# A change to a kernel

A Trainium2 kernel in raw Bass. Each change is traced through the code before it is run; then its result is given, and at the end why.

## The inputs

From the reference program:

~~~python
kernel_name = 'mk_sandwich_d1_jaxref_r4_b49a8e'
~~~

The reference program's inputs, by name, type and shape:

~~~text
L0_attn_input_tensor: float32 [8, 1024, 256]
L0_attn_Wx: float32 [512, 256]
L0_attn_Wz: float32 [512, 256]
L0_attn_conv_w: float32 [512, 1, 4]
L0_attn_conv_b: float32 [512]
L0_attn_Wb: float32 [512, 512]
L0_attn_Wc: float32 [512, 512]
L0_attn_Wdt: float32 [8, 512]
L0_attn_b_dt: float32 [8]
L0_attn_log_a: float32 [8]
L0_attn_d_param: float32 [8]
L0_attn_gn_w: float32 [512]
L0_attn_gn_b: float32 [512]
L0_attn_Wout: float32 [256, 512]
L0_ffn_w1: float32 [1024, 256]
L0_ffn_b1: float32 [1024]
L0_ffn_w2: float32 [256, 1024]
L0_ffn_b2: float32 [256]
~~~

## The kernel

This version passes the check below. Parts that the changes do not touch are left out, as marked.

~~~python
from contextlib import ExitStack
import concourse.bass as bass
from concourse import mybir
F32 = mybir.dt.float32
F16 = mybir.dt.float16
# ... lines 6 to 11 stand in the diff
TAPS = 4
FF = 1024
EPS = 1e-5
BLK = 512
NJ = T // BLK
NQ = BLK // P
KD = D // P
KI = INNER // P
HP = P // HD
KF = FF // P
HALO = TAPS - 1
# ... lines 23 to 31 stand in the diff
    def ago(self, n):
        return Batch(self.b, self.d - n)
# ... lines 34 to 42 left out
class Signal:
    def __init__(self, sem, each, step=1):
        self.sem, self.each, self.step = sem, each, step
    def count(self, t, n):
        return Count(self.sem, t.b, self.each * self.step, ((t.d + 1) * self.each + n) * self.step)
    def prime(self, eng):
        eng.sem_inc(self.sem, self.each * self.step)
# ... lines 50 to 53 left out
        for n, key in enumerate(keys):
# ... lines 55 to 57 left out
        self.read = {}
    def bank(self, key):
        return self.tensors[self.place[key][0]]
    def full_sem(self, key):
        return self.full_sems[self.place[key][0]]
    def full(self, t, key):
        k, m = self.place[key]
        if self.freed is not None:
            return Count(self.full_sems[k], 0, 0, self.once[k] + m + 1)
        return Count(self.full_sems[k], t.b, self.each[k], self.once[k] + (t.d + 1) * self.each[k] + m + 1)
    def empty(self, t, key):
        k, m = self.place[key]
        if m == 0 and self.freed is not None:
            return self.freed[k]
        of = self.last_use(k) if m == 0 else [x for x in self.keys if self.place[x] == (k, m - 1)][0]
        signal, n = self.read[of]
        if t is None:
            return signal, n
        return signal.count(t.ago(1) if m == 0 else t, n)
# ... lines 77 to 81 left out
def turn_steps(first, last):
    def own(*keys):
        return [("own", *k) for k in keys]
    def tail(*keys):
        return [("tail", *k) for k in keys]
    steps = []
    for j in range(NJ):
# ... lines 89 to 97 left out
        else:
            steps += own(("xi", 1, 0), ("xi", 1, 1), ("turn", 0, NQ - 1), ("conv", 1, 0), ("head_stat", 0, 1))
            steps += own(("xi", 1, 2), ("conv", 1, 1), ("xi", 1, 3), ("silu_table",), ("z", 1, 0), ("z_in", 1, 0))
            steps += own(("silu", 1, 0), ("conv", 1, 2), ("z", 1, 1), ("z_in", 1, 1), ("silu", 1, 1), ("xs", 1, 0))
            steps += own(("conv", 1, 3), ("z", 1, 2), ("z_in", 1, 2), ("silu", 1, 2), ("xs", 1, 1))
            steps += own(("z", 1, 3), ("z_in", 1, 3), ("silu", 1, 3), ("xs", 1, 2), ("xs", 1, 3))
# ... lines 104 to 118 stand in the diff
        steps += own(("head_stat", j, 0)) + tail(("end_add", j))
    return [s for s in steps if not (first and s[0] == "tail") and not (last and s[0] == "next")]
def first_norm():
    return [("own", "in_stat", 0), ("own", "in_norm", 0)]
def last_tail():
    def hidden(j, first, end):
        return [("H", j, f) for f in range(first, end)]
    steps = [("turn", NJ - 1, NQ - 1), ("head_stat", NJ - 1, 1), ("gn_sum",), ("gn_mean",), ("gn_root",), ("gn_fold",)]
# ... lines 127 to 133 left out
def mamba_sandwich_kernel(nc, x, Wx, Wz, conv_w, conv_b, Wb, Wc, Wdt, b_dt, log_a, d_param, gn_w, gn_b,
                          Wout, w1, b1, w2, b2, out):
    ctx = ExitStack()
    with ctx:
        def sb(name, shape, dt=F32):
            return ctx.enter_context(nc.sbuf_tensor(name, shape, dt))
        def sem(name):
# ... lines 141 to 152 stand in the diff
        WcT = [sb(f"WcT{i}", [P, KI, HEADS * NS], F16) for i in range(2)]
        WdtT = [sb(f"WdtT{i}", [P, KI, HEADS], F16) for i in range(2)]
        WoutT = sb("WoutT", [P, KI, D])
        sign1T = sb("sign1T", [P, KD, FF], F16)
# ... lines 157 to 167 left out
        skip = sb("skip", [P, KI])
# ... lines 169 to 174 left out
        xi = sb("xi", [P, KI, HALO + BLK])
# ... lines 176 to 180 left out
        BT = sb("BT", [P, KI, BLK])
        CT = sb("CT", [P, KI, BLK])
        def small(name, dt=F32):
            return sb(name, [P, NQ, HEADS], dt)
        v_dt, abs_v, exp_v, one_e, e_back, e_rest, log_u = (small(n) for n in (
            "v_dt", "abs_v", "exp_v", "one_e", "e_back", "e_rest", "log_u"))
# ... lines 187 to 196 stand in the diff
        bt = [sb(f"bt{r}", [P, HEADS * NS]) for r in range(2)]
        yk = [sb(f"yk{r}", [P, HEADS, HD]) for r in range(2)]
        state = sb("state", [P, KI, P])
        LNS = ("in", "mid", "ff", "end")
# ... lines 201 to 228 left out
        before = [("Wx", k) for k in range(KD)] + [("Wz", k) for k in range(KD)]
        before += [("Wb", k) for k in range(KI)] + [("Wc", k) for k in range(KI)] + [("Wdt", 0)]
        before += [("Wout", k) for k in range(KI // 2)]
# ... lines 232 to 238 stand in the diff
                return [*heads_of[0], ("X", *at), ("Bt", *at), *heads_of[1]]
            if kind == "carry":
                return [("YI", *at), ("St", *at)]
            if kind == "back":
                return [("Y", *at)]
            if kind == "uT":
                return [("uT", *at, k) for k in range(KD)]
            return {"turn": [("YT", *at)], "gn_mean": [("gn",)]}.get(kind, [])
        own_keys, tail_keys, in_keys = [], [], []
        for who, kind, *at in turn_steps(False, False):
# ... lines 249 to 256 stand in the diff
        IN = BANKS - 1
        setup = Ring(psum[:IN], full_sems[:IN], before, [0] * IN, freed=[None] * IN)
# ... lines 259 to 271 left out
        def full(t, key):
            return ring_of(t, key).full(t, key)
        def empty(t, key):
            return ring_of(t, key).empty(t, key)
        def bank(t, key):
            return ring_of(t, key).bank(key)
        def full_sem(t, key):
# ... lines 279 to 284 stand in the diff
        dve_set = sem("dve_set")
        low_set = sem("low_set")
        wide_set = sem("wide_set")
        alpha2_read = sem("alpha2_read")
        a_exp = sem("a_exp")
        stats_seen = sem("stats_seen")
        state_seen = sem("state_seen")
        decay_seen = sem("decay_seen")
        NCH = NJ * NQ
        x_in = [Signal(sem(f"x_in{j}"), 1, step=16) for j in range(NJ)]
        u_in = [Signal(sem(f"u_in{j}"), 1, step=16) for j in range(NJ)]
        stored = [Signal(sem(f"stored{j}"), 1, step=16) for j in range(NJ)]
# ... lines 297 to 299 left out
        ln_rstd = {w: Signal(sem(f"ln_rstd_{w}"), NJ) for w in LNS}
        xn_made = Signal(sem("xn_made"), NJ * NQ)
        xh_hi = Signal(sem("xh_hi"), NJ * KD)
        xh_lo = Signal(sem("xh_lo"), NJ * KD)
        halo = Signal(sem("halo"), NJ)
        xi_out = Signal(sem("xi_out"), NJ * KI)
        tap_out = Signal(sem("tap_out"), NJ * KI)
        conv_out = Signal(sem("conv_out"), NJ * KI * (TAPS - 1))
        xs_out = Signal(sem("xs_out"), NJ * KI)
        z_read = Signal(sem("z_read"), NJ * KI)
        zs_out = Signal(sem("zs_out"), KI)
        sh_hi = Signal(sem("sh_hi"), NJ * KI)
# ... lines 312 to 325 stand in the diff
        xdt_out = Signal(sem("xdt_out"), NCH)
        xdw_out = Signal(sem("xdw_out"), NCH)
        bt_out = Signal(sem("bt_out"), NCH)
        yk_part = Signal(sem("yk_part"), NCH)
        yk_out = Signal(sem("yk_out"), NCH)
        st_zero = Signal(sem("st_zero"), 1)
        st_scaled = Signal(sem("st_scaled"), NCH)
        st_out = Signal(sem("st_out"), NCH * HP)
        yT_out = Signal(sem("yT_out"), NCH)
        gn_st = Signal(sem("gn_st"), NJ * 2 * KI)
        gn_mo = Signal(sem("gn_mo"), KI)
        gn_step = Signal(sem("gn_step"), 8)
        gn_rs = Signal(sem("gn_rs"), 1)
        yn_out = Signal(sem("yn_out"), NJ * 2 * KI)
        g_out = Signal(sem("g_out"), KI)
        g_late = Signal(sem("g_late"), (2 * NJ - 1) * KI)
        mid_out = Signal(sem("mid_out"), NJ * NQ)
        u_out = Signal(sem("u_out"), NJ * NQ)
        un_out = Signal(sem("un_out"), NJ * NQ)
        uh_hi = Signal(sem("uh_hi"), NJ * KD)
        uh_lo = Signal(sem("uh_lo"), NJ * KD)
        hf_out = Signal(sem("hf_out"), NJ * KF)
# ... lines 348 to 350 left out
        y2_out = Signal(sem("y2_out"), NJ * NQ // 2)
        y2_norm = Signal(sem("y2_norm"), NJ * NQ)
        o_out = Signal(sem("o_out"), NJ * NQ)
        def ffn_buffer(t, j):
            return xn if isinstance(t.b, int) and (t.b + t.d, j) == (NB - 1, NJ - 1) else y2
# ... lines 356 to 361 stand in the diff
        def per_head(ap):
# ... lines 363 to 372 stand in the diff
            m = (n - 2) % NCH
            return (t.ago(1) if n < 2 else t), m // NQ, m % NQ
# ... lines 375 to 377 left out
        read = {("gn",): (gn_step, 3)}
        for j in range(NJ):
            for k in range(KD):
                read[("xT", j, k)] = xh_lo, j * KD + k + 1
                read[("uT", j, k)] = uh_lo, j * KD + k + 1
            for c in range(KI):
# ... lines 384 to 389 stand in the diff
                for name, signal in (("X", xdt_out), ("Bt", bt_out), ("YI", yk_part), ("Y", yk_out), ("YT", yT_out)):
                    read[(name, j, q)] = signal, n + 1
                read[("St", j, q)] = st_out, (n + 1) * HP
# ... lines 393 to 409 left out
            run([("own", "xT", 0, k) for k in range(KD)] + turn_steps(True, False), 0, handlers)
# ... lines 411 to 416 left out
        def _(sp):
# ... lines 418 to 471 left out
            for j in range(NJ):
# ... lines 473 to 497 stand in the diff
                def step(t, j):
                    pool.wait_ge(*ln_eps[w].count(t, j + 1))
                    pool.tensor_tensor(rstd[w][:, :], var_eps[w][:, :], power[:, 0:NQ], ALU.pow)\
                        .then_inc(ln_rstd[w].sem, 1)
                return step
            def head_root(t):
                pool.wait_ge(*gn_step.count(t, 5))
                pool.tensor_tensor(gn_rstd[:, :], gn_var[:, :], power[:, 0:KI], ALU.pow).then_inc(gn_rs.sem, 1)
# ... lines 506 to 515 left out
            def add_middle(t, j):
                for i in range(NQ):
                    pool.wait_ge(*y2_norm.count(t, j * NQ + i + 1))
                    pool.tensor_tensor(u[j][:, i, :], u[j][:, i, :], ffn_buffer(t, j)[:, i, :], ALU.add)\
                        .then_inc(o_out.sem, 1)
            def gate(t, j, m):
                n = 2 * j + m
                for c in range(KI if n else 0):
# ... lines 524 to 537 stand in the diff
                    pool.wait_ge(*full(t.ago(1), ("YI", NJ - 1, NQ - 1)))
                    pool.wait_ge(*st_out.count(t.ago(1), NCH * HP))
                    pool.sem_inc(state_seen, 1)
                    pool.memset(state[:, :, :], 0.0).then_inc(st_zero.sem, 1)
                for g in range(HP):
                    pool.wait_ge(*seg_exp.count(t, n * HP + g + 1))
                    pool.sem_inc(decay_seen, 1)
                    pool.affine_select(out=mt[n % 2][:, g], in_=mt[n % 2][:, g], compare_op=ALU.is_ge, fill=0.0, base=0,
                                       pattern=[[0, KI], [1, P]], channel_multiplier=-1).then_inc(decay_masked.sem, 1)
                pool.wait_ge(*xdt_out.count(t, n + 1))
                if q == 0:
                    pool.wait_ge(*decays_out.count(t, j + 1))
                s, sj, sq = two_before(t, n)
                pool.wait_ge(*full(s, ("St", sj, sq)))
                pool.tensor_tensor(xdw[n % 2][:, :, :], xdt[n % 2][:, :, :], per_head(decays[:, 1, q, :]), ALU.mult)\
                    .then_inc(xdw_out.sem, 1)
            def carry(t, j, q):
                n = ch(j, q)
                pool.wait_ge(*full(t, ("YI", j, q)))
                if n == 0:
                    pool.wait_ge(*st_zero.count(t, 1))
                else:
                    pool.wait_ge(*st_out.count(t, n * HP))
                st = state[:, :, :].rearrange("p c (g n) -> p (c g) n", g=HP)
                pool.tensor_tensor(st, st, per_head(decays[:, 2, q, :]), ALU.mult).then_inc(st_scaled.sem, 1)
            handlers = {
# ... lines 564 to 577 stand in the diff
                nc.scalar.activation(dst, setup.bank(key)[:, :], ACT.Copy, scale=SW).then_inc(w_split, 1)
# ... lines 579 to 597 left out
            for k in range(KD):
                for m in range(2):
                    act.wait_ge(*setup.full(None, ("w1", k, m)))
                    nc.scalar.activation(sign1T[:, k, m * 512:(m + 1) * 512], setup.bank(("w1", k, m))[:, :],
# ... lines 602 to 608 stand in the diff
            def input_high(t, j, k):
                s, sj = before_block(t, j)
                act.wait_ge(*full(t, ("xT", j, k)))
                act.wait_ge(*full(s, ("z", sj, KI - 1)))
                nc.scalar.activation(xh[0][:, k, :], bank(t, ("xT", j, k))[:, :], ACT.Copy).then_inc(xh_hi.sem, 1)
# ... lines 614 to 660 left out
            def step_log(t, j):
                act.wait_ge(*dt_step.count(t, j * DT + 3))
                nc.scalar.activation(log_u[:, :, :], one_e[:, :, :], ACT.Ln).then_inc(dt_act.sem, 1)
            def skip_term(t, j):
                act.wait_ge(*xs_out.count(t, (j + 1) * KI))
                act.wait_ge(*full(t.ago(1), ("Wo", j, NQ // 2 - 1)))
                for c in range(KI):
                    nc.scalar.activation(yT[:, c, j * BLK:(j + 1) * BLK], xs[:, c, :], ACT.Copy,
                                         scale=skip[:, c:c + 1]).then_inc(skip_out.sem, 1)
            def project_c(t, j, c):
                s, sj = before_block(t, j)
                for need in latest(full(t, ("C", j, c)), full(s, ("YI", sj, NQ - 1))):
# ... lines 673 to 678 stand in the diff
                act.wait_ge(*st_scaled.count(s, (sj + 1) * NQ))
                act.wait_ge(*yk_part.count(s, (sj + 1) * NQ))
                nc.scalar.activation(decays[:, :, :, :].rearrange("p a q h -> p (a q h)"),
                                     bank(t, ("sums", j))[:, 0:3 * NQ * HEADS], ACT.Exp).then_inc(decays_out.sem, 1)
            def front(t, j, q):
                n = ch(j, q)
                s, sj, sq = two_before(t, n)
# ... lines 686 to 689 left out
                                         bank(t, ("seg", j, q, g))[:, :], ACT.Exp).then_inc(seg_exp.sem, 1)
                act.wait_ge(*full(t, ("Bt", j, q)))
                nc.scalar.activation(bt[n % 2][:, :], bank(t, ("Bt", j, q))[:, :], ACT.Copy).then_inc(bt_out.sem, 1)
            def carry(t, j, q):
                n = ch(j, q)
                s, sj, sq = two_before(t, n)
# ... lines 696 to 709 left out
            def middle_high(t, j):
                s, sj = before_block(t, j)
                for k in range(KD):
                    for need in latest(full(t, ("uT", j, k)), full(s, ("H", sj, KF - 1))):
                        act.wait_ge(*need)
                    nc.scalar.activation(uh[0][:, k, :], bank(t, ("uT", j, k))[:, :], ACT.Copy).then_inc(uh_hi.sem, 1)
            def hidden(t, j, f):
                act.wait_ge(*full(t, ("H", j, f)))
                act.wait_ge(*hh_lo.count(t, j * KF + f - 1))
                nc.scalar.activation(hf[f % 2][:, :], bank(t, ("H", j, f))[:, :], ACT.Gelu,
                                     bias=b1_col[:, f:f + 1], scale=alpha1[:, f:f + 1]).then_inc(hf_out.sem, 1)
# ... lines 721 to 732 stand in the diff
                for i in range(NQ):
# ... lines 734 to 736 left out
                dve.sem_inc(stats_seen, 1)
# ... lines 738 to 758 left out
                nc.vector.tensor_tensor(xh[1][:, k, :], bank(t, ("xT", j, k))[:, :], xh[0][:, k, :],
                                        ALU.subtract).then_inc(xh_lo.sem, 1)
# ... lines 761 to 782 left out
            def step_mid(t, j):
# ... lines 784 to 791 left out
            def step_out(t, j):
                s = j * DT
                dve.wait_ge(*dt_act.count(t, j * 2 + 2))
                nc.vector.scalar_tensor_tensor(out=dt_raw[:, :, :], in0=v_dt[:, :, :], scalar=0.0, in1=log_u[:, :, :],
                                               op0=ALU.max, op1=ALU.add).then_inc(dt_step.sem, 1)
                dve.wait_ge(*dt_step.count(t, s + 6))
                nc.vector.tensor_tensor(dt_t[:, :, :], dt_raw[:, :, :], e_rest[:, :, :], ALU.add).then_inc(dt_step.sem, 1)
                dve.wait_ge(*dt_step.count(t, s + 7))
                nc.vector.tensor_tensor(da_raw[:, :, :], dt_t[:, :, :], a_row[:, None, :].to_broadcast([P, NQ, HEADS]),
                                        ALU.mult).then_inc(da_seen.sem, 1)
# ... lines 802 to 812 stand in the diff
                    dve.wait_ge(*need)
                if j == 0:
# ... lines 815 to 828 stand in the diff
                s, sj, sq = two_before(t, n)
                for need in latest(full(t, ("X", j, q)), full(s, ("Y", sj, sq))):
                    dve.wait_ge(*need)
                dve.wait_ge(*xdw_out.count(s, ch(sj, sq) + 1))
                nc.vector.tensor_tensor(xdt[r][:, :, :], heads(bank(t, ("X", j, q))[:, :]), per_head(dt_t[:, q, :]),
                                        ALU.mult).then_inc(xdt_out.sem, 1)
                for g in range(HP):
                    dve.wait_ge(*full(t, ("S", j, q, g)))
                    dve.wait_ge(*decay_masked.count(t, n * HP + g + 1))
                    v = mt[r][:, g].rearrange("p c t -> p (c t)")
                    nc.vector.tensor_tensor(v, bank(t, ("S", j, q, g))[:, :], v, ALU.mult).then_inc(mt_out.sem, 1)
            def carry(t, j, q):
                n = ch(j, q)
                dve.wait_ge(*full(t, ("St", j, q)))
                dve.wait_ge(*st_scaled.count(t, n + 1))
# ... lines 844 to 849 left out
            def back(t, j, q):
# ... lines 851 to 855 left out
            def turn(t, j, q):
# ... lines 857 to 919 left out
                    nc.vector.tensor_tensor(uh[1][:, k, :], bank(t, ("uT", j, k))[:, :], uh[0][:, k, :],
                                            ALU.subtract).then_inc(uh_lo.sem, 1)
# ... lines 922 to 947 left out
            def back_and_ffn(t, j, m):
                back(t, j, m)
                ffn_out(t.ago(1), j, m)
# ... lines 951 to 961 stand in the diff
                w, k = halves[key[0]], key[1]
# ... lines 963 to 967 left out
            nc.vector.scalar_tensor_tensor(out=WdtT[1][:, :, :], in0=setup.bank(("Wdt", 0))[:, 0:KI * HEADS]
                                           .rearrange("p (k h) -> p k h", k=KI), scalar=SW, in1=WdtT[0][:, :, :],
                                           op0=ALU.mult, op1=ALU.subtract).then_inc(low_set, 1)
# ... lines 971 to 977 stand in the diff
            dve.wait_ge(arrived["vectors"], 16 * VECTORS)
            nc.vector.tensor_scalar(last_tap[:, :], taps[:, :, TAPS - 1], 1.0 / SW, None, ALU.mult).then_inc(dve_set, 1)
# ... lines 980 to 982 left out
            nc.vector.tensor_scalar(a_row[:, :], a_row[:, :], -1.0, None, ALU.mult).then_inc(dve_set, 1)
            dve.wait_ge(arrived["w1"], 16)
            nc.vector.tensor_reduce(alpha1[:, :], w1_in, AX_X, ALU.add, apply_absolute_value=True).then_inc(dve_set, 1)
            dve.wait_ge(dve_set, 4)
            nc.vector.tensor_scalar(alpha1[:, :], alpha1[:, :], 1.0 / D, None, ALU.mult).then_inc(dve_set, 1)
# ... lines 988 to 998 stand in the diff
                    pe.wait_ge(*setup.empty(None, key))
                for n, part in enumerate(parts):
                    rows, w = part.shape[0], setup.bank(key)
                    mm = nc.tensor.transpose(w[:, n * rows:(n + 1) * rows], part, ident[0:rows, 0:rows])
                mm.then_inc(setup.full_sem(key), 1)
# ... lines 1004 to 1061 left out
            def step_size(t, j):
# ... lines 1063 to 1066 left out
                for q in range(NQ):
                    for a, (k, i, h) in enumerate(terms):
                        mm = nc.tensor.matmul(bank(t, key)[:, q * HEADS:(q + 1) * HEADS], sh[h][:, k, cols(q)],
                                              WdtT[i][:, k, :], start=(a == 0), stop=(a == len(terms) - 1))
                mm.then_inc(full_sem(t, key), 1)
            def project_b(t, j, c):
                first = (lambda k: sh_lo.count(t, j * KI + k + 1)) if c == 0 else None
# ... lines 1074 to 1099 stand in the diff
                        pe.wait_ge(*need)
                    for c in range(KI):
                        mm = nc.tensor.transpose(bank(t, key)[:, cols(c)], src[:, c, cols(q)], ident[:, :])
                    mm.then_inc(full_sem(t, key), 1)
                for g in range(HP):
# ... lines 1105 to 1107 left out
                    for c in range(KI):
                        mm = nc.tensor.matmul(bank(t, key)[:, cols(c)], BT[rows, c, cols(q)], CT[rows, c, cols(q)],
                                              start=True, stop=True)
                    mm.then_inc(full_sem(t, key), 1)
            def carry(t, j, q):
# ... lines 1113 to 1117 left out
                for c in range(KI):
                    mm = nc.tensor.matmul(bank(t, key)[:, cols(c)], CT[:, c, cols(q)], state[:, c, :],
# ... lines 1120 to 1183 left out
            def ffn_products(t, j, m):
                key = ("O", j, m)
                pe.wait_ge(*empty(t, key))
                for i in (2 * m, 2 * m + 1):
                    terms = [(f, p) for f in range(KF) for p in range(2)]
                    for a, (f, p) in enumerate(terms):
                        if i == p == 0:
                            pe.wait_ge(*hh_lo.count(t, j * KF + f + 1))
                        mm = nc.tensor.matmul(bank(t, key)[:, (i % 2) * D:(i % 2 + 1) * D], hh[p][:, f, cols(i)],
# ... lines 1193 to 1199 left out
            def back_and_ffn(t, j, m):
# ... lines 1201 to 1203 left out
                    next(others)
                for _ in others:
# ... lines 1206 to 1212 stand in the diff
        "L0_attn_Wc", "L0_attn_Wdt", "L0_attn_b_dt", "L0_attn_log_a", "L0_attn_d_param", "L0_attn_gn_w",
        "L0_attn_gn_b", "L0_attn_Wout", "L0_ffn_w1", "L0_ffn_b1", "L0_ffn_w2", "L0_ffn_b2"]
# ... lines 1215 to 1229 left out
~~~

## The check

Each version is built for the chip and then run in the instruction-level simulator with its race detector on. The run must end, and the outputs must be finite and agree with the reference within bounds. A version can fail by a data race, a semaphore race, a deadlock, NaN or inf, wrong values, a read of memory that it has not written, or a refusal by the build. The simulator fills memory that was never written with NaN and refuses most reads of bytes that still belong to an earlier tile. The race detector takes semaphore waits and drains, with what follows from them, as order. Queue order serves between TensorE's matmuls and transposes, except in the row-tile case below; on another engine it does not order a compute instruction's write after an earlier compute instruction's read, whatever the distance. It also counts as data races, when nothing orders them, two engines on one PSUM bank and 32-partition quadrant, reads included; two matmuls from different row tiles of one tiling mode into one bank and quadrant; and two Pool instructions in which different Q7 cores both read or both write the same 16 partitions, the cores being counted from each operand's start partition. A wait on an engine's compute instruction covers its earlier compute instructions. Most reads of SBUF or PSUM bytes last written under another tensor's name are refused, padding included.

## Change 1, to the kernel above

~~~diff
--- before.py
+++ after.py
@@ -6,6 +6,7 @@
 ALU = mybir.AluOpType
 ACT = mybir.ActivationFunctionType
 AX_X = mybir.AxisListType.X
+AX_XY = mybir.AxisListType.XY
 P = 128
 NB, T, D = 8, 1024, 256
 INNER, HEADS, HD, NS = 512, 8, 64, 64
@@ -23,9 +24,11 @@
 SW = 256.0
 SX = 256.0
 SG = 64.0
-DECAY_FLOOR = -10000.0
+DECAY_FLOOR = -110.0
 BANKS = 8
 OWN_BANKS = 5
+PARTS = P // (NQ * HEADS)
+HALF = P // 2
 class Batch:
     def __init__(self, b, d=0):
         self.b, self.d = b, d
@@ -104,15 +107,15 @@
             steps += tail(("Wo", 1, 0), ("Wo", 1, 1))
         steps += tail(("mid_stat", j)) + own(("B", j, 0), ("dt", j), ("log", j))
         steps += tail(("mid_norm", j)) + own(("B", j, 1), ("decay", j)) + tail(("ff_stat", j), ("gelu_table",))
-        steps += own(("B", j, 2), ("seg", j, 0)) + tail(("ff_norm", j)) + own(("B", j, 3), ("seg", j, 1))
+        steps += own(("B", j, 2)) + tail(("ff_norm", j)) + own(("B", j, 3))
         steps += tail(("gate", 1, 0), ("gate", 1, 1)) if j == 0 else []
-        steps += own(("C", j, 0)) + tail(("uT", j)) + own(("skip", j), ("C", j, 1)) + tail(("H", j, 0), ("H", j, 1))
+        steps += own(("C", j, 0), ("cums", j)) + tail(("uT", j)) + own(("skip", j), ("C", j, 1)) + tail(("H", j, 0), ("H", j, 1))
         steps += own(("C", j, 2)) + tail(("H", j, 2), ("H", j, 3)) + own(("C", j, 3)) + tail(("H", j, 4), ("H", j, 5))
         steps += own(("sums", j)) + tail(("H", j, 6), ("H", j, 7)) + own(("decays", j))
         who, nj = ("next", 0) if j else ("own", 1)
         both = [[("own", "back" if first else "back+O", j, m)] for m in range(2)]
-        steps += own(("front", j, 0), ("seg", j, 2), ("front", j, 1), ("carry", j, 0)) + both[0]
-        steps += own(("front", j, 2), ("seg", j, 3), ("carry", j, 1)) + [(who, "in_stat", nj)] + both[1]
+        steps += own(("front", j, 0), ("front", j, 1), ("carry", j, 0)) + both[0]
+        steps += own(("front", j, 2), ("carry", j, 1)) + [(who, "in_stat", nj)] + both[1]
         steps += own(("turn", j, 0)) + [(who, "in_norm", nj)] + own(("front", j, 3)) + [(who, "xT", nj, 0)]
         steps += tail(("end_stat", j)) + own(("carry", j, 2), ("back", j, 2), ("turn", j, 1)) + [(who, "xT", nj, 1)]
         steps += tail(("end_root", j), ("end_norm", j)) + own(("carry", j, 3), ("turn", j, 2), ("back", j, 3))
@@ -141,12 +144,15 @@
             return ctx.enter_context(nc.semaphore(name))
         ident = sb("ident", [P, P])
         upto = sb("upto", [P, P])
-        upto_h = sb("upto_h", [P, P], F16)
         after = sb("after", [P, P])
-        after_h = sb("after_h", [P, P], F16)
         ones = sb("ones", [P, P])
         head_mean = sb("head_mean", [P, P])
         power = sb("power", [P, 4])
+        of_head = sb("of_head", [P, HEADS])
+        of_chunk = sb("of_chunk", [P, NQ])
+        minus_low = sb("minus_low", [P, 1])
+        head_mask = sb("head_mask", [P, HP, KI, P], F16)
+        chunk_mask = sb("chunk_mask", [P, NQ, P], F16)
         WxT = [sb(f"WxT{i}", [P, KD, INNER], F16) for i in range(2)]
         WzT = [sb(f"WzT{i}", [P, KD, INNER], F16) for i in range(2)]
         WbT = [sb(f"WbT{i}", [P, KI, HEADS * NS], F16) for i in range(2)]
@@ -187,10 +193,13 @@
         dt_raw = small("dt_raw")
         dt_t = small("dt_t")
         da_raw = small("da_raw")
-        da = small("da")
-        da_hi, da_lo = small("da_hi", F16), small("da_lo", F16)
+        da_wide = sb("da_wide", [P, PARTS, NQ * HEADS])
+        da = da_wide[:, 0, :]
         decays = sb("decays", [P, 3, NQ, HEADS])
-        seg = [[sb(f"seg{i}{r}", [P, HP, KI, P], F16) for r in range(2)] for i in range(2)]
+        cum_hi = sb("cum_hi", [P, P], F16)
+        cum = sb("cum", [P, P], F16)
+        of_source = sb("of_source", [P, NQ, P], F16)
+        of_target = sb("of_target", [P, HP, KI, P], F16)
         mt = [sb(f"mt{r}", [P, HP, KI, P]) for r in range(2)]
         xdt = [sb(f"xdt{r}", [P, HEADS, HD]) for r in range(2)]
         xdw = [sb(f"xdw{r}", [P, HEADS, HD]) for r in range(2)]
@@ -232,7 +241,7 @@
         before += [("w2", f) for f in range(KF // 2)] + [("w1", k, m) for k in range(KD) for m in range(2)]
         before += [("alpha2", 0)]
         def uses(kind, *at):
-            if kind in ("xT", "xi", "z", "B", "C", "dt", "sums", "Wo", "H", "O"):
+            if kind in ("xT", "xi", "z", "B", "C", "dt", "cums", "sums", "Wo", "H", "O"):
                 return [(kind, *at)]
             if kind == "front":
                 heads_of = [[(name, *at, g) for g in range(HP)] for name in ("seg", "S")]
@@ -249,8 +258,8 @@
             if kind == "back+O":
                 own_keys += uses("back", *at)
                 who, kind = "tail", "O"
-            (tail_keys if who == "tail" else in_keys if kind in ("xT", "sums") else own_keys).extend(uses(kind, *at))
-        in_keys.sort(key=lambda key: (key[1], key[0] == "sums", key))
+            (tail_keys if who == "tail" else in_keys if kind in ("xT", "cums", "sums") else own_keys).extend(uses(kind, *at))
+        in_keys.sort(key=lambda key: (key[1], ("xT", "cums", "sums").index(key[0]), key))
         last_keys = [key for _, kind, *at in last_tail() for key in uses(kind, *at)]
         full_sems = [sem(f"bank_full{k}") for k in range(BANKS)]
         psum = [ctx.enter_context(nc.psum_tensor(f"bank{k}", [P, 512], F32)) for k in range(BANKS)]
@@ -279,6 +288,8 @@
             return ring_of(t, key).full_sem(key)
         masks_zero = sem("masks_zero")
         masks_made = sem("masks_made")
+        picks = sem("picks")
+        ends_set = sem("ends_set")
         arrived = {w: sem(f"arrived_{w}") for w in ("Wx", "Wz", "Wb", "Wc", "Wdt", "Wout", "w1", "w2", "vectors")}
         w_split = sem("w_split")
         act_set = sem("act_set")
@@ -312,14 +323,15 @@
         sh_lo = Signal(sem("sh_lo"), NJ * KI)
         B_out = Signal(sem("B_out"), NJ * KI)
         C_out = Signal(sem("C_out"), NJ * KI)
-        DT = 10
+        DT = 8
         dt_step = Signal(sem("dt_step"), NJ * DT)
         dt_act = Signal(sem("dt_act"), NJ * 2)
         da_seen = Signal(sem("da_seen"), NJ)
+        cum_high = Signal(sem("cum_high"), NJ)
+        cum_split = Signal(sem("cum_split"), NJ)
+        ends_made = Signal(sem("ends_made"), NJ * 2)
         decays_out = Signal(sem("decays_out"), NJ)
         skip_out = Signal(sem("skip_out"), NJ * KI)
-        seg_hi = Signal(sem("seg_hi"), NCH)
-        seg_lo = Signal(sem("seg_lo"), NCH)
         seg_exp = Signal(sem("seg_exp"), NCH * HP)
         decay_masked = Signal(sem("decay_masked"), NCH * HP)
         mt_out = Signal(sem("mt_out"), NCH * HP)
@@ -356,6 +368,7 @@
         x_v = x.rearrange("b (j q p) d -> b j p q d", j=NJ, p=P)
         out_v = out.rearrange("b (j q p) d -> b j p q d", j=NJ, p=P)
         VECTORS = 8 + HP
+        MASKS_ZERO, MASKS_MADE = 7, HP + 3
         DVE_SETUP, ACT_SETUP = 5, KI // 2 + 2 * KD + KF // 2
         def ch(j, q):
             return j * NQ + q
@@ -363,10 +376,6 @@
             return ap[:, :, None].to_broadcast([P, HEADS, HD])
         def heads(ap):
             return ap.rearrange("p (h n) -> p h n", h=HEADS)
-        def every_head(mask):
-            return mask[:, None, None, :].to_broadcast([P, HP, KI, P])
-        def every_token(part, q):
-            return part[:, q, :].rearrange("p (c g) -> p g c", g=HP)[:, :, :, None].to_broadcast([P, HP, KI, P])
         def before_block(t, j):
             return (t.ago(1), NJ - 1) if j == 0 else (t, j - 1)
         def two_before(t, n):
@@ -384,6 +393,7 @@
                 for name, signal in (("xi", tap_out), ("z", z_read), ("B", B_out), ("C", C_out)):
                     read[(name, j, c)] = signal, j * KI + c + 1
             read[("dt", j)] = dt_step, j * DT + 1
+            read[("cums", j)] = cum_split, j + 1
             read[("sums", j)] = decays_out, j + 1
             for q in range(NQ):
                 n = ch(j, q)
@@ -473,25 +483,21 @@
                 sp.wait_ge(*stored[j].count(Batch(NB - 1), 1))
         @block.gpsimd
         def _(pool):
-            for t, v in ((ident, 0.0), (upto, 1.0), (upto_h, 1.0), (after, 1.0),
-                                        (after_h, 1.0), (ones, 1.0), (head_mean, 0.0),
-                                        (power, -0.5)):
+            for t, v in ((ident, 0.0), (upto, 1.0), (after, 1.0), (ones, 1.0), (head_mean, 0.0), (power, -0.5)):
                 pool.memset(t[:, :], v).then_inc(masks_zero, 1)
             pool.memset(no_halo[:, :, :], 0.0).then_inc(masks_zero, 1)
-            pool.wait_ge(masks_zero, 9)
+            pool.wait_ge(masks_zero, MASKS_ZERO)
             for g in range(HP):
                 pool.memset(head_mean[g * HD:(g + 1) * HD, g * HD:(g + 1) * HD], 1.0 / HD).then_inc(masks_made, 1)
                 pool.wait_ge(masks_made, g + 1)
             pool.affine_select(out=ident[:, :], in_=ident[:, :], compare_op=ALU.not_equal, fill=1.0, base=0,
                                pattern=[[-1, P]], channel_multiplier=1).then_inc(masks_made, 1)
-            for t in (upto, upto_h):
-                pool.affine_select(out=t[:, :], in_=t[:, :], compare_op=ALU.is_ge, fill=0.0, base=0,
-                                   pattern=[[1, P]], channel_multiplier=-1).then_inc(masks_made, 1)
-            for t in (after, after_h):
-                pool.affine_select(out=t[:, :], in_=t[:, :], compare_op=ALU.is_ge, fill=0.0, base=-1,
-                                   pattern=[[-1, P]], channel_multiplier=1).then_inc(masks_made, 1)
-            pool.wait_ge(masks_made, 7)
-            for s in (*ln_rstd.values(), gn_rs, u_out, y2_out, o_out, xdw_out, st_zero, st_scaled, seg_lo, g_late,
+            pool.affine_select(out=upto[:, :], in_=upto[:, :], compare_op=ALU.is_ge, fill=0.0, base=0,
+                               pattern=[[1, P]], channel_multiplier=-1).then_inc(masks_made, 1)
+            pool.affine_select(out=after[:, :], in_=after[:, :], compare_op=ALU.is_ge, fill=0.0, base=-1,
+                               pattern=[[-1, P]], channel_multiplier=1).then_inc(masks_made, 1)
+            pool.wait_ge(masks_made, MASKS_MADE)
+            for s in (*ln_rstd.values(), gn_rs, u_out, y2_out, o_out, xdw_out, st_zero, st_scaled, g_late,
                       decay_masked):
                 s.prime(pool)
             def inverse_root(w):
@@ -524,14 +530,6 @@
                     at = slice(n * BLK // 2, (n + 1) * BLK // 2)
                     pool.wait_ge(*yn_out.count(t, n * KI + c + 1))
                     pool.tensor_tensor(yT[:, c, at], yT[:, c, at], zs[:, c, at], ALU.mult).then_inc(g_late.sem, 1)
-            def segments(t, j, q):
-                n = ch(j, q)
-                if q == 0:
-                    pool.wait_ge(*dt_step.count(t, (j + 1) * DT))
-                s, sj, sq = two_before(t, n)
-                pool.wait_ge(*full(s, ("seg", sj, sq, HP - 1)))
-                pool.tensor_tensor(seg[1][n % 2][:, :, :, :], every_head(upto_h), every_token(da_lo, q), ALU.mult)\
-                    .then_inc(seg_lo.sem, 1)
             def front(t, j, q):
                 n = ch(j, q)
                 if n == 0:
@@ -564,14 +562,24 @@
                 "in_stat": inverse_root("in"), "mid_stat": inverse_root("mid"), "ff_stat": inverse_root("ff"),
                 "end_root": inverse_root("end"), "gn_root": head_root, "mid_norm": add_input,
                 "O": add_bias, "back+O": lambda t, j, m: add_bias(t.ago(1), j, m), "end_add": add_middle,
-                "gate": gate, "seg": segments, "front": front, "carry": carry}
+                "gate": gate, "front": front, "carry": carry}
             run(first_norm(), 0, handlers)
+            pool.wait_ge(picks, 3)
+            pool.tensor_copy(head_mask[:, :, :, :], of_head[:, :].rearrange("p (c g) -> p g c", g=HP)[:, :, :, None]
+                             .to_broadcast([P, HP, KI, P])).then_inc(ends_set, 1)
+            pool.tensor_copy(chunk_mask[:, :, :], of_chunk[:, :, None].to_broadcast([P, NQ, P])).then_inc(ends_set, 1)
+            pool.wait_ge(ends_set, 2)
+            pool.tensor_scalar(of_target[HALF:P, :, :, :], head_mask[HALF:P, :, :, :], -1.0, None, ALU.mult)\
+                .then_inc(ends_set, 1)
+            pool.wait_ge(ends_set, 3)
+            pool.tensor_copy(of_source[0:HALF, :, :], chunk_mask[0:HALF, :, :]).then_inc(ends_set, 1)
+            pool.wait_ge(ends_set, 4)
             pool.wait_ge(arrived["vectors"], 16 * VECTORS)
             all_batches(pool, handlers)
         @block.scalar
         def _(act):
-            for s in (xh_hi, halo, xi_out, tap_out, xs_out, z_read, zs_out, sh_hi, C_out, dt_act, decays_out, skip_out,
-                      seg_exp, bt_out, yk_part, yn_out, uh_hi, hf_out):
+            for s in (xh_hi, halo, xi_out, tap_out, xs_out, z_read, zs_out, sh_hi, C_out, dt_act, cum_high, decays_out,
+                      skip_out, seg_exp, bt_out, yk_part, yn_out, uh_hi, hf_out):
                 s.prime(act)
             def high_half(dst, key):
                 act.wait_ge(*setup.full(None, key))
@@ -602,7 +610,7 @@
                                          ACT.Sign).then_inc(act_set, 1)
             act.wait_ge(arrived["vectors"], 16 * VECTORS)
             nc.scalar.activation(a_row[:, :], a_row[:, :], ACT.Exp).then_inc(a_exp, 1)
-            act.wait_ge(masks_zero, 9)
+            act.wait_ge(masks_zero, MASKS_ZERO)
             act.wait_ge(dve_set, DVE_SETUP)
             def table(func):
                 return lambda t: nc.scalar.activation(table_in[:, :], ones[:, 0:1], func)
@@ -673,6 +681,11 @@
                     act.wait_ge(*need)
                 nc.scalar.activation(CT[:, c, :], bank(t, ("C", j, c))[:, :], ACT.Copy, scale=1.0 / (SW * SX))\
                     .then_inc(C_out.sem, 1)
+            def cum_top(t, j):
+                s, sj = before_block(t, j)
+                act.wait_ge(*full(t, ("cums", j)))
+                act.wait_ge(*cum_split.count(s, sj + 1))
+                nc.scalar.activation(cum_hi[:, :], bank(t, ("cums", j))[:, 0:P], ACT.Copy).then_inc(cum_high.sem, 1)
             def decay_exp(t, j):
                 act.wait_ge(*full(t, ("sums", j)))
                 s, sj = before_block(t, j)
@@ -721,12 +734,12 @@
             all_batches(act, {
                 "silu_table": table(ACT.Silu), "gelu_table": table(ACT.Gelu), "xT": input_high, "xi": project_x,
                 "z_in": gate_in, "z_silu": gate_silu, "silu": x_silu, "xs": x_high, "dt": step_exp,
-                "log": step_log, "skip": skip_term, "C": project_c, "decays": decay_exp, "front": front, "carry": carry,
+                "log": step_log, "cums": cum_top, "skip": skip_term, "C": project_c, "decays": decay_exp, "front": front, "carry": carry,
                 "gate": head_normalise, "uT": middle_high, "H": hidden})
         @block.vector
         def _(dve):
             for s in (*ln_stats.values(), *ln_moments.values(), *ln_eps.values(), xn_made, xh_lo, conv_out, sh_lo, B_out,
-                      dt_step, da_seen, seg_hi, mt_out, xdt_out, yk_out, st_out, yT_out, gn_st, gn_mo, gn_step, g_out,
+                      dt_step, da_seen, cum_split, ends_made, mt_out, xdt_out, yk_out, st_out, yT_out, gn_st, gn_mo, gn_step, g_out,
                       mid_out, un_out, uh_lo, hh_hi, hh_lo, y2_scaled, y2_norm):
                 s.prime(dve)
             def statistics(w, t, j, tile, ready):
@@ -802,11 +815,9 @@
                 dve.wait_ge(*da_seen.count(t, j + 1))
                 p, pj = before_block(t, j)
                 dve.wait_ge(*full(p, ("sums", pj)))
-                nc.vector.tensor_scalar(da[:, :, :], da_raw[:, :, :], DECAY_FLOOR, None, ALU.max).then_inc(dt_step.sem, 1)
-                dve.wait_ge(*dt_step.count(t, s + 8))
-                nc.vector.tensor_copy(da_hi[:, :, :], da[:, :, :]).then_inc(dt_step.sem, 1)
-                dve.wait_ge(*dt_step.count(t, s + 9))
-                nc.vector.tensor_tensor(da_lo[:, :, :], da[:, :, :], da_hi[:, :, :], ALU.subtract).then_inc(dt_step.sem, 1)
+                nc.vector.tensor_scalar(da_wide[:, :, :], da_raw[:, :, :].rearrange("p q h -> p (q h)")[:, None, :]
+                                        .to_broadcast([P, PARTS, NQ * HEADS]), DECAY_FLOOR, None, ALU.max)\
+                    .then_inc(dt_step.sem, 1)
             def project_b(t, j, c):
                 s, sj = before_block(t, j)
                 for need in latest(full(t, ("B", j, c)), full(s, ("S", sj, NQ - 1, HP - 1))):
@@ -815,14 +826,20 @@
                     dve.wait_ge(*zs_out.count(t, KI))
                 nc.vector.tensor_scalar(BT[:, c, :], bank(t, ("B", j, c))[:, :], 1.0 / (SW * SX), None, ALU.mult)\
                     .then_inc(B_out.sem, 1)
-            def segments(t, j, q):
-                n = ch(j, q)
-                if q == 0:
-                    dve.wait_ge(*dt_step.count(t, (j + 1) * DT))
-                s, sj, sq = two_before(t, n)
-                dve.wait_ge(*full(s, ("seg", sj, sq, HP - 1)))
-                nc.vector.tensor_tensor(seg[0][n % 2][:, :, :, :], every_head(upto_h), every_token(da_hi, q), ALU.mult)\
-                    .then_inc(seg_hi.sem, 1)
+            def decay_ends(t, j):
+                s, sj = before_block(t, j)
+                dve.wait_ge(*cum_high.count(t, j + 1))
+                nc.vector.scalar_tensor_tensor(out=cum[:, :], in0=cum_hi[:, :], scalar=minus_low[:, 0:1],
+                                               in1=bank(t, ("cums", j))[:, 0:P], op0=ALU.mult, op1=ALU.add)\
+                    .then_inc(cum_split.sem, 1)
+                dve.wait_ge(*cum_split.count(t, j + 1))
+                dve.wait_ge(*full(s, ("seg", sj, NQ - 1, HP - 1)))
+                nc.vector.tensor_tensor(
+                    of_target[0:HALF, :, :, :].rearrange("p g c t -> p (g c) t"),
+                    cum[0:HALF, None, :].to_broadcast([HALF, HEADS, P]),
+                    head_mask[0:HALF, :, :, :].rearrange("p g c t -> p (g c) t"), ALU.mult).then_inc(ends_made.sem, 1)
+                nc.vector.tensor_tensor(of_source[HALF:P, :, :], cum[HALF:P, None, :].to_broadcast([HALF, NQ, P]),
+                                        chunk_mask[HALF:P, :, :], ALU.mult).then_inc(ends_made.sem, 1)
             def front(t, j, q):
                 n = ch(j, q)
                 r = n % 2
@@ -951,11 +968,18 @@
             handlers = {
                 "back+O": back_and_ffn, "in_stat": input_stats, "in_norm": input_norm, "xT": input_low,
                 "conv": convolve, "xs": x_low,
-                "dt": step_in, "log": step_mid, "decay": step_out, "B": project_b, "seg": segments, "front": front,
+                "dt": step_in, "log": step_mid, "decay": step_out, "B": project_b, "cums": decay_ends, "front": front,
                 "carry": carry, "back": back, "turn": turn, "head_stat": head_stats, "gn_sum": head_moments, "gn_root": head_variance,
                 "gn_fold": head_fold, "gate": gate, "mid_stat": middle_stats, "mid_norm": middle_norm,
                 "ff_stat": ff_stats, "ff_norm": ff_norm, "uT": middle_low, "H": hidden_split, "O": ffn_out,
                 "end_stat": end_stats, "end_norm": end_norm}
+            dve.wait_ge(masks_made, MASKS_MADE)
+            nc.vector.tensor_reduce(of_head[:, :], ident[:, :].rearrange("p (a h) -> p h a", h=HEADS), AX_X, ALU.add)\
+                .then_inc(picks, 1)
+            nc.vector.tensor_reduce(of_chunk[:, :], ident[:, :].rearrange("p (a q h) -> p q a h", q=NQ, h=HEADS), AX_XY,
+                                    ALU.add).then_inc(picks, 1)
+            nc.vector.tensor_reduce(minus_low[:, :], ident[:, :].rearrange("p (a i n) -> p i a n", a=2, i=2)[:, 1], AX_XY,
+                                    ALU.add, negate=True).then_inc(picks, 1)
             run(first_norm(), 0, handlers)
             halves = {"Wx": WxT, "Wz": WzT, "Wb": WbT, "Wc": WcT}
             for n, key in enumerate(lows[:-1]):
@@ -971,7 +995,7 @@
             dve.wait_ge(arrived["w2"], 16)
             nc.vector.tensor_reduce(alpha2[:, :], w2_in, AX_X, ALU.add, apply_absolute_value=True).then_inc(dve_set, 1)
             dve.wait_ge(dve_set, 1)
-            dve.wait_ge(masks_zero, 9)
+            dve.wait_ge(masks_zero, MASKS_ZERO)
             for k in range(KD):
                 nc.vector.tensor_scalar(alpha2_wide[k], ones[:, :], alpha2[:, k:k + 1], 1.0 / (FF * SG),
                                         ALU.mult, ALU.mult).then_inc(wide_set, 1)
@@ -988,11 +1012,12 @@
             dve.wait_ge(dve_set, DVE_SETUP)
             dve.wait_ge(alpha2_read, 1)
             dve.wait_ge(low_set, 2 * KD + 2 * KI + 1)
+            dve.wait_ge(ends_set, 4)
             all_batches(dve, handlers)
         @block.tensor
         def _(pe):
-            pe.wait_ge(masks_made, 7)
-            pe.wait_ge(masks_zero, 9)
+            pe.wait_ge(masks_made, MASKS_MADE)
+            pe.wait_ge(masks_zero, MASKS_ZERO)
             rings[2].prime(pe)
             def turn_weights(key, parts, id_=None):
                 if setup.place[key][1]:
@@ -1074,26 +1099,29 @@
                 split_product(t, ("B", j, c), WbT, sh, KI, c, first)
             def project_c(t, j, c):
                 split_product(t, ("C", j, c), WcT, sh, KI, c)
+            def running_sums(t, j):
+                key = ("cums", j)
+                pe.wait_ge(*dt_step.count(t, (j + 1) * DT))
+                pe.wait_ge(*empty(t, key))
+                nc.tensor.matmul(bank(t, key)[:, 0:P], da_wide[:, :, :].rearrange("p a n -> p (a n)"), upto[:, :],
+                                 start=True, stop=True).then_inc(full_sem(t, key), 1)
             def decay_sums(t, j):
                 key = ("sums", j)
-                pe.wait_ge(*dt_step.count(t, j * DT + 8))
                 pe.wait_ge(*empty(t, key))
                 for n, w in enumerate((upto, after, ones)):
-                    mm = nc.tensor.matmul(bank(t, key)[:, n * NQ * HEADS:(n + 1) * NQ * HEADS], w[:, :],
-                                          da[:, :, :].rearrange("p q h -> p (q h)"), start=True, stop=True)
+                    mm = nc.tensor.matmul(bank(t, key)[:, n * NQ * HEADS:(n + 1) * NQ * HEADS], w[:, :], da,
+                                          start=True, stop=True)
                 mm.then_inc(full_sem(t, key), 1)
             def front(t, j, q):
                 n = ch(j, q)
-                pe.wait_ge(*seg_hi.count(t, n + 1))
-                pe.wait_ge(*seg_lo.count(t, n + 1))
+                if q == 0:
+                    pe.wait_ge(*ends_made.count(t, (j + 1) * 2))
                 for g in range(HP):
                     key = ("seg", j, q, g)
                     pe.wait_ge(*empty(t, key))
-                    for i in range(2):
-                        mm = nc.tensor.matmul(bank(t, key)[:, :], after_h[:, :],
-                                              seg[i][n % 2][:, g].rearrange("p c t -> p (c t)"),
-                                              start=(i == 0), stop=(i == 1))
-                    mm.then_inc(full_sem(t, key), 1)
+                    nc.tensor.matmul(bank(t, key)[:, :], of_source[:, q, :],
+                                     of_target[:, g].rearrange("p c t -> p (c t)"), start=True, stop=True)\
+                        .then_inc(full_sem(t, key), 1)
                 for name, src in (("X", xs), ("Bt", BT)):
                     key = (name, j, q)
                     for need in latest(empty(t, key), B_out.count(t, (j + 1) * KI), C_out.count(t, (j + 1) * KI)):
@@ -1206,7 +1234,7 @@
                     pass
             all_batches(pe, {
                 "xT": turn_input, "xi": project_x, "z": project_z, "dt": step_size, "B": project_b, "C": project_c,
-                "sums": decay_sums, "front": front, "carry": carry, "back": back, "turn": turn, "gn_mean": head_means,
+                "cums": running_sums, "sums": decay_sums, "front": front, "carry": carry, "back": back, "turn": turn, "gn_mean": head_means,
                 "Wo": attention_out, "uT": turn_middle, "H": hidden, "O": ffn_out,
                 "back+O": back_and_ffn})
 _INS = ["L0_attn_input_tensor", "L0_attn_Wx", "L0_attn_Wz", "L0_attn_conv_w", "L0_attn_conv_b", "L0_attn_Wb",
~~~

### Trace

1. The diff, in order:
- Constants: AX_XY, DECAY_FLOOR -10000 to -110, PARTS = 128/(4*8) = 4, HALF = 64.
- `turn_steps` loses "seg" and gains ("cums", j) after ("C", j, 0).
- SBUF loses upto_h, after_h, the old da, da_hi, da_lo and four seg tiles. It gains of_head, of_chunk, minus_low, head_mask, chunk_mask, da_wide, cum_hi, cum, of_source and of_target.
- "cums" joins in_keys. DT goes from 10 to 8.
- New semaphores: picks, ends_set, cum_high, cum_split, ends_made. seg_hi and seg_lo go.
- Pool makes fewer masks and builds the constant halves. ACT gains `cum_top`. DVE gets a wide clamp, `decay_ends` and three reductions. PE gets `running_sums` and one seg matmul per g.

2. Mask counts. Six memsets plus no_halo make 7 = MASKS_ZERO. Two head_mean memsets, ident, upto and after make 5 = HP + 3. All old literals 9 and 7 in the printed waits are replaced. These close.

3. Do the selectors pick the right rows? da_wide column m is a*32 + q*8 + h. of_head sums ident columns with j mod 8 = h, so partition p gets 1 at h = p mod 8. of_chunk reduces (a, h) and gives 1 at q = (p // 8) mod 4. minus_low takes i = 1, columns 32..63 and 96..127, negated: -1 on those partitions, 0 elsewhere. Shapes [P,8], [P,4] and [P,1] match, and the outputs are fp32.

4. The mathematics. `running_sums` gives cum[m, t] = sum over s <= t of da[s, m mod 32]. With `in0=cum_hi, scalar=minus_low, in1=bank`, rows 0..31 and 64..95 hold fp16(cum), and rows 32..63 and 96..127 hold cum - hi. The seg product over k = 0..63 gives hi + lo at t. Over k = 64..127 it gives cum[s] times -1. The result is cum[t] - cum[s] for head c*HP + g, equal to the old sum over s < s' <= t when t >= s. At the floor, 128*110 = 14080 is inside fp16. A cum near 100 leaves a residual near 0.03 and an error near 1e-5. Clamping at -110 changes only factors below exp(-110), which are zero in effect.

5. What happens at t < s? The old product was 0 there and exp gave 1. Now cum[t] - cum[s] is positive, at most 127*110 = 13970, and exp overflows fp32 above about 88.7. mt may then hold inf. Pool's `affine_select` with `fill=0.0`, `pattern=[[0, KI], [1, P]], channel_multiplier=-1` keeps t >= s and replaces the rest. DVE multiplies only after `decay_masked.count(t, n * HP + g + 1)`, so inf meets no multiplication by zero. Whether the sum passes 88.7 depends on log_a and dt, whose values are not printed. The stated check asks for finite outputs, and no inf reaches them. A risk remains if intermediates are screened.

6. Setup ordering. DVE waits masks_made 5, makes the picks, then runs first_norm. Pool makes its masks before it needs DVE, so there is no cycle. Pool waits picks 3, writes head_mask and chunk_mask and waits 2. It then writes of_target[64:128] and waits 3, writes of_source[0:64] and waits 4. The operand starting at partition 64 puts different Q7 cores on those partitions. The Trainium skill's GPSIMD page says consecutive Pool instructions are no barrier between cores; the waits on both sides separate them. DVE waits ends_set 4 before the batches, which also covers its own write of minus_low through picks.

7. dt_step. dt_raw is followed by the wait for s + 6, dt_t by the wait for s + 7, and the wide clamp makes s + 8. DT = 8 therefore fits: j = 0 ends at 8 plus the prime, j = 1 at 16. PE waits (j + 1)*DT. `decay_sums` lost its dt_step wait, but `running_sums` is earlier on PE with the full one. Rewriting da_wide waits full(p, sums), whose PE instruction follows cums, so both reads are covered.

8. PSUM input bank. Sorted in_keys are xT 0 0, xT 0 1, cums 0, sums 0, xT 1 0, xT 1 1, cums 1, sums 1, which is also the step order. cums waits on xh_lo. sums waits on cum_split, posted by DVE after cum_high from ACT. ACT and DVE reads of the bank are ordered, and both precede the next PE write. `ring_of` is left out.

9. cum_hi and cum reuse. For j = 1 ACT waits cum_split of block 0 before rewriting cum_hi. Does DVE rewrite cum after its own two reads? cum_high(1) follows full cums 1. PE issued that after front(0, 0), which waited ends_made 2, so the chain closes it. For batch 1, j = 0, the same chain runs through block 1. In the first trip the primes serve.

10. of_target and of_source. DVE waits cum_split for its own RAW and full(s, seg, NQ-1, HP-1) for PE's last read. PE waits ends_made (j + 1)*2 at q = 0: 2, then 4, above the prime of 4. For q = 1..3 the contents stay. The Pool halves come through ends_set 4. Every byte of both tiles is written under its own name.

11. Operand legality. STT has one PSUM input. The tensor_tensor pairs both start at partition 0 or both at 64, so they share a quadrant. Both seg operands are fp16, N = 512 fills one bank, and the fp32 cums output is 128 columns. SBUF loses 512 + 256 + 8192 bytes and gains 7220, so it shrinks.

12. Removed waits. DVE's wait on dt_step (j + 1)*DT went with `segments`; DVE reads dt_t in front, covered by the wait for s + 7. Pool reads decays behind decays_out. PE's seg_lo guarded only the seg tiles. For mt reuse the ACT lines 686-689 are left out and unchanged.

13. Progress. PE cums needs DVE "decay", an earlier step. DVE decay_ends needs ACT cum_top and an earlier seg, and sums needs decay_ends. All follow step order, with no cycle.

14. Forecast. No race or count fault appears. The riskiest new access is DVE's rewrite of cum after its own reads, closed by `pe.wait_ge(*ends_made.count(t, (j + 1) * 2))` through cums and cum_high. The main remaining doubt is an overflow in the masked triangle, which affine_select overwrites. A pass is more likely than not.

Verdict before the run: it passes the check (chance of passing: 63 in 100).

### Result

The version produced NaN or inf.

~~~text
NonfiniteError: dt.float32@bank2_set:[[512, 128], [1, 512]]_acted has 222 nonfinite elements, 0.3387451171875%
~~~

## Trying a fix

Step 5 found it: in the t < s triangle the one seg product is positive and `ACT.Exp` overflows. The message's 222 nonfinite elements are 0.3387% of bank2's 128 x 512 activated elements. `affine_select` comes too late, so the argument must be lowered before the exponential.

~~~diff
--- before.py
+++ after.py
@@ -26,4 +26,5 @@
 SG = 64.0
 DECAY_FLOOR = -110.0
+FUTURE = -30000.0
 BANKS = 8
 OWN_BANKS = 5
@@ -154,4 +155,6 @@
         head_mask = sb("head_mask", [P, HP, KI, P], F16)
         chunk_mask = sb("chunk_mask", [P, NQ, P], F16)
+        ident_h = sb("ident_h", [P, P], F16)
+        future_h = sb("future_h", [P, KI, P], F16)
         WxT = [sb(f"WxT{i}", [P, KD, INNER], F16) for i in range(2)]
         WzT = [sb(f"WzT{i}", [P, KD, INNER], F16) for i in range(2)]
@@ -569,10 +572,13 @@
                              .to_broadcast([P, HP, KI, P])).then_inc(ends_set, 1)
             pool.tensor_copy(chunk_mask[:, :, :], of_chunk[:, :, None].to_broadcast([P, NQ, P])).then_inc(ends_set, 1)
-            pool.wait_ge(ends_set, 2)
+            pool.tensor_copy(ident_h[:, :], ident[:, :]).then_inc(ends_set, 1)
+            pool.tensor_scalar(future_h[:, :, :], after[:, None, :].to_broadcast([P, KI, P]), FUTURE, None, ALU.mult)\
+                .then_inc(ends_set, 1)
+            pool.wait_ge(ends_set, 4)
             pool.tensor_scalar(of_target[HALF:P, :, :, :], head_mask[HALF:P, :, :, :], -1.0, None, ALU.mult)\
                 .then_inc(ends_set, 1)
-            pool.wait_ge(ends_set, 3)
+            pool.wait_ge(ends_set, 5)
             pool.tensor_copy(of_source[0:HALF, :, :], chunk_mask[0:HALF, :, :]).then_inc(ends_set, 1)
-            pool.wait_ge(ends_set, 4)
+            pool.wait_ge(ends_set, 6)
             pool.wait_ge(arrived["vectors"], 16 * VECTORS)
             all_batches(pool, handlers)
@@ -1013,5 +1019,5 @@
             dve.wait_ge(alpha2_read, 1)
             dve.wait_ge(low_set, 2 * KD + 2 * KI + 1)
-            dve.wait_ge(ends_set, 4)
+            dve.wait_ge(ends_set, 6)
             all_batches(dve, handlers)
         @block.tensor
@@ -1121,5 +1127,7 @@
                     pe.wait_ge(*empty(t, key))
                     nc.tensor.matmul(bank(t, key)[:, :], of_source[:, q, :],
-                                     of_target[:, g].rearrange("p c t -> p (c t)"), start=True, stop=True)\
+                                     of_target[:, g].rearrange("p c t -> p (c t)"), start=True, stop=False)
+                    nc.tensor.matmul(bank(t, key)[:, :], ident_h[:, :],
+                                     future_h[:, :, :].rearrange("p c t -> p (c t)"), start=False, stop=True)\
                         .then_inc(full_sem(t, key), 1)
                 for name, src in (("X", xs), ("Bt", BT)):
~~~

The second matmul adds -30000 where s > t and zero elsewhere. The forbidden sum is at most 13970 - 30000, so its exponential is zero; allowed entries keep their values. The two fp16 tiles take 1280 bytes, within what the change freed. The `ends_set` counts become 4, 5 and 6, and PE sees the tiles through DVE and `ends_made`. The main risk is a fault that the early stop hid, in the ordering or in fp16 accuracy. Chance of passing: 80 in 100.

The patched version passed the check.

The pass confirms that the positive exponent was the fault and that the added counts and 1280 bytes fit; it was not run on a chip. The patch cures the fault for the check: no inf is written any more. It gives up the change's single seg product, since each g again takes two matmuls. Pool's `affine_select` stays, though the masked entries should now already be zero.

## Why change 1 failed

The check fails an inf that an activation writes on the way, even if it is later overwritten. That rests on the message and the check. Before the change, `after_h` against `upto_h` times the decays gave an empty sum for t < s, so exponent 0 and exp 1. By the code the inf never reached the product, because DVE waits `decay_masked` after the fill; no chip run is shown.

On a chip. Only the checker objects to this; by the code and the pages no harm to the result on a chip follows (not run).

The trace in hindsight. Step 5 went wrong. It found the positive exponent and the overflow, then closed it with "no inf reaches them", reading the check as one on outputs only. The check lists "NaN or inf" as a failure of its own, apart from wrong values. The step's last sentence named the screening of intermediates as a risk but did not follow it.

Input values were not printed, but an average decay of about 0.7 per token over 127 tokens is enough, and a floor of -110 permits far more. Step 14 called overflow the main remaining doubt, yet leaned on the late mask and ranked the rewrite of `cum`, already closed by waits, as the riskiest access.

The other counts hold on recount: 7220 bytes gained against 8960 removed, DT = 8, masks 7 and 5, and the order cums before sums. The failing run stopped at the exp and could not test what follows; the patched version passed with DT, the mask counts and that order unchanged, while it raised the `ends_set` waits and added 1280 bytes.

To carry over. When a sum over an interval is replaced by a difference of running sums before an exp, bound the exponent on the masked side too. A mask applied after the exp does not satisfy a check that screens intermediates for inf.
